# A change to a kernel

A Trainium2 kernel in raw Bass. Each change is traced through the code before it is run; then its result is given, and at the end why.

## The inputs

From the reference program:

~~~python
kernel_name = 'mk_gnn_preln_d4_gnn_r16_3c1c4b'
~~~

The reference program's inputs, by name, type and shape:

~~~text
x: float32 [3125, 128]
src: int32 [100000]
dst: int32 [100000]
edge_type_16: int32 [100000]
edge_weight: float32 [100000]
L0_gnn_W1: float32 [128, 128]
L0_gnn_a_src1: float32 [4, 32]
L0_gnn_a_dst1: float32 [4, 32]
L0_gnn_b1: float32 [128]
L0_gnn_W2: float32 [128, 128]
L0_gnn_a_src2: float32 [4, 32]
L0_gnn_a_dst2: float32 [4, 32]
L0_gnn_b2: float32 [128]
L1_gnn_weights: float32 [4, 128, 128]
L2_gnn_Wself1: float32 [128, 128]
L2_gnn_Wneigh1: float32 [128, 128]
L2_gnn_b1: float32 [128]
L2_gnn_Wself2: float32 [128, 128]
L2_gnn_Wneigh2: float32 [128, 128]
L2_gnn_b2: float32 [128]
L2_gnn_Wself3: float32 [128, 128]
L2_gnn_Wneigh3: float32 [128, 128]
L2_gnn_b3: float32 [128]
L2_gnn_Wskip1: float32 [128, 128]
L2_gnn_Wskip2: float32 [128, 128]
L2_gnn_g1: float32 [128]
L2_gnn_beta1: float32 [128]
L2_gnn_g2: float32 [128]
L2_gnn_beta2: float32 [128]
L2_gnn_g3: float32 [128]
L2_gnn_beta3: float32 [128]
L2_gnn_a1: float32 []
L2_gnn_a2: float32 []
L2_gnn_a3: float32 []
L3_gnn_edge_emb_W: float32 [16, 32]
L3_gnn_msg_W: float32 [128, 160]
L3_gnn_msg_b: float32 [128]
L3_gnn_upd_W: float32 [128, 128]
L3_gnn_upd_b: float32 [128]
L3_gnn_ln_g: float32 [128]
L3_gnn_ln_b: float32 [128]
~~~

## The kernel

This version passes the check below. Parts that the changes do not touch are left out, as marked.

~~~python
from contextlib import ExitStack
import concourse.bass as bass
from concourse import mybir
F32 = mybir.dt.float32
BF16 = mybir.dt.bfloat16
I32 = mybir.dt.int32
ALU = mybir.AluOpType
ACT = mybir.ActivationFunctionType
AX = mybir.AxisListType
N = 3125
D = 128
E = 100000
HEADS = 4
HC = D // HEADS
TYPES = 16
TP = 128
NT = 25
CH = 7
CW = 448
NP = CH * CW
TL = NP - (NT - 1) * TP
XL = N - (NT - 1) * TP
TS = N // NT
EC = 784
# ... lines 25 to 31 stand in the diff
class Order:
    def __init__(self, eng, sem):
        self.eng, self.sem, self.n, self.off = eng, sem, 0, 0
# ... lines 35 to 38 left out
    def add(self, ins):
# ... lines 40 to 43 left out
def sweep(eng, n, body):
    def at(t):
# ... lines 46 to 53 left out
def steps(eng, g, body, order=None, ordered=0, slots=2):
    turns = EC // g // slots
    for i in range(slots):
        body(i, i, i < 2)
    start = order.n if order else 0
    with eng.Fori(1, turns) as i:
        for u in range(slots):
            if order:
                order.off = (i - 1) * (slots * ordered)
            body(i * slots + u, u, False)
    if order:
        assert order.n == start + slots * ordered
        order.n, order.off = start + slots * ordered * (turns - 1), 0
def group(i, g):
    return slice(g * i, g * i + g) if isinstance(i, int) else bass.ds(i * g, g)
class EdgeSteps:
    def __init__(self, g, areas, dt, upto, ones, loaded, rows, eq_done, summed, targets, copied, added):
        self.g, self.upto, self.ones = g, upto, ones
        self.loaded, self.rows, self.eq_done, self.summed = loaded, rows, eq_done, summed
        self.targets, self.copied, self.added = targets, copied, added
        n, d = g * g * TP, g * TP
        size = n + 2 * d
        self.words = size if dt == F32 else (size + 1) // 2
        self.eq, self.diagonal, self.eqd = [], [], []
        for a in areas:
            a = a[:, 0:self.words] if dt == F32 else a[:, 0:self.words].bitcast(dt)
            self.eq.append(a[:, 0:n].rearrange("p (b n) -> p b n", b=g))
            self.diagonal.append(a[:, 0:n + d].rearrange("p (b n) -> p b n", b=g)[:, :, 0:TP])
            self.eqd.append(a[:, n + d:n + 2 * d].rearrange("p (b n) -> p b n", b=g))
def graph_layers(nc, x, src, dst, etype, eweight, W1, as1, ad1, b1, W2, as2, ad2, b2, LW,
# ... lines 84 to 86 left out
    with ExitStack() as ctx:
        def sb(name, shape, dt=F32):
            return ctx.enter_context(nc.sbuf_tensor(name, shape, dt))
        sems = {}
        def S(name):
            if name not in sems:
                sems[name] = ctx.enter_context(nc.semaphore(name))
            return sems[name]
        count_d = nc.dram_tensor("edge_count", [NP * NP + JUNK, 1], F32).ap()
# ... lines 96 to 103 stand in the diff
        X, Dinv, H, Sf, Df, P0, P1, P2, P3 = (arr(k) for k in range(9))
        seg = fm[0:TP, 5 * NP:9 * NP].rearrange("p (h n) -> p h n", h=HEADS)
        tiles = sb("tiles", [128, 3 * NP])
        A = [tiles[0:TP, s * NP:(s + 1) * NP] for s in range(3)]
        NM = sb("node_major", [TP, NT, D])
        hs = sb("stationary_tile", [TP, 3, D])
        edges = sb("edges", [TP, 3, EC], I32)
        srcI, dstI, typeI = (edges[:, k, :] for k in range(3))
# ... lines 112 to 121 left out
        def col(name):
            if name not in col_at:
                col_at[name] = len(col_at)
                assert len(col_at) <= 64
            return cols[:, col_at[name]:col_at[name] + 1]
        s8 = sb("s8", [TP, NT * HEADS])
        s2 = sb("s2", [TP, NT * HEADS])
        s1 = sb("s1", [TP, NT * HEADS])
# ... lines 130 to 137 stand in the diff
              for s in range(3)]
        smaxD = tiles[0:TP, 0:NT * D]
        accs = tiles[:, 8256:8256 + 2 * CW].rearrange("p (g n) -> p g n", g=2)
# ... lines 141 to 147 stand in the diff
        upto_b = sb("upto_b", [TP, TP], BF16)
        ones_b = sb("ones_b", [TP, 2], BF16)
# ... lines 150 to 159 stand in the diff
        jk = sb("junk_step", [TP, 2, GB])
# ... lines 161 to 176 stand in the diff
        SIN = [H, Df, Sf]
        NM_ATT, NM_V, NM_S, NM_MSG, NM_LAST = [1, 2], [3, 4, 5], [6, 7, 8], 9, 10
        SEG_ALL = [HEADS * NT * (k + 1) + 3 * HEADS for k in range(2)]
        BIG = ctx.enter_context(nc.psum_tensor("BIG", [128, CH, 512], F32))
# ... lines 181 to 186 stand in the diff
        ROWS = [(k, h) for k in range(2) for h in range(HEADS)]
        ROWS_AT = {0: ROWS[0:2], 22: ROWS[2:5], 23: ROWS[5:8]}
        def ch(a):
# ... lines 190 to 204 left out
        for n, _ in loads:
            mat(n)
        asel, adel, selA, selB, denA, denB = (mat(n) for n in ("asel", "adel", "selA", "selB", "denA", "denB"))
        pick = sb("pick", [128, HEADS, TP])
        weT = sb("weT", [32, D])
        type_part = sb("type_part", [TYPES, D])
# ... lines 211 to 214 left out
        def _(sp):
            full = (NT - 1) * TP
            sp.dma_start(NM[:, 0:NT - 1, :], x[0:full, :].rearrange("(t p) n -> p t n", p=TP)).then_inc(S("x_loaded"), 16)
            sp.dma_start(NM[0:XL, NT - 1, :], x[full:, :]).then_inc(S("x_loaded"), 16)
            sp.wait_ge(S("zero_tile"), 1)
            for m, flat, sem in ((count_m, count_d, "count_cleared"), (weight_m, weight_d, "weight_cleared")):
                with sp.Fori(0, NT - 1) as t:
# ... lines 222 to 230 stand in the diff
                        sp.wait_ge(S("seg_step"), t * HEADS + (HEADS * NT * k + HEADS))
                    else:
                        sp.wait_ge(S("tile_free"), t + (NT * (k - 2) + 1))
                    n = rows_of(t)
                    sp.dma_start(A[s][0:n, :], matrix[bass.ds(t * TP, TP), :] if not isinstance(t, int)
                                 else matrix[t * TP:t * TP + n, :]).then_inc(S(f"tile_in{s}"), 16)
                sweep(sp, k, body)
            def attention(layer):
                for q in range(CH):
                    base = 25 * (CH * layer + q)
                    def body(t, s, turn):
                        sp.wait_ge(S("w_made"), t + (base + 1))
                        n = rows_of(t)
                        rows_t = bass.ds(t * TP, TP) if not isinstance(t, int) else slice(t * TP, t * TP + n)
# ... lines 245 to 251 stand in the diff
                if layer:
                    sp.wait_ge(S("attended"), 1 * CH)
                stream(count_m, k)
                k += 1
                sp.wait_ge(S("seg_step"), SEG_ALL[layer])
                attention(layer)
            sp.wait_ge(S("attended"), 2 * CH)
            sp.wait_ge(S("weights_added"), 16 * EC)
            for j in range(3):
                stream(weight_m, k)
                k += 1
# ... lines 263 to 275 stand in the diff
        @block.gpsimd
        def _(pool):
            o = Order(pool, S("pool_order"))
            o(nc.gpsimd.memset(A[0], 0.0))
            pool.nop().then_inc(S("zero_tile"), 1)
# ... lines 281 to 285 left out
            pool.nop().then_inc(S("pads_made"), 1)
# ... lines 287 to 297 left out
            o(nc.gpsimd.affine_select(out=ident, in_=ident, compare_op=ALU.not_equal, fill=1.0,
                                      base=0, pattern=[[-1, 128]], channel_multiplier=1))
            o(nc.gpsimd.affine_select(out=upto[:, :], in_=upto[:, :], compare_op=ALU.is_ge, fill=0.0, base=0,
                                      pattern=[[1, TP]], channel_multiplier=-1))
# ... lines 302 to 307 left out
            for g, (sel, den) in enumerate(((selA, denA), (selB, denB))):
                for e in range(2):
                    f = slice(64 * g + HC * e, 64 * g + HC * e + HC)
# ... lines 311 to 317 stand in the diff
                pool.wait_ge(S("edge_targets"), i + 1)
                pool.wait_ge(S("edge_sums"), i + 1)
                if not (first and s == 0):
                    pool.wait_ge(S("counts_added"), i * (16 * GB))
                pool.nop(nofuse=True)
                for a in range(GB):
                    nc.gpsimd.indirect_dma_start(
                        out=count_d, out_offset=bass.IndirectOffsetOnAxis(ap=idx[:, s, a:a + 1], axis=0),
                        in_=vs[:, s, a, 3:4], in_offset=None, bounds_check=NP * NP + JUNK - 1,
                        compute_op=ALU.add).then_inc(S("counts_added"), 16)
            steps(pool, GB, scatter)
            pool.wait_ge(S("counts_added"), 16 * EC)
            pool.nop().then_inc(S("count_done"), 1)
            pool.wait_ge(S("weight_cleared"), 16 * (NT + 1))
            def scatter_weights(i, s, first):
                o(nc.gpsimd.tensor_copy(wvs[:, s, :], wsum[:, group(i, GB)]))
                o(nc.gpsimd.tensor_copy(wis[:, s, :], widx[:, group(i, GB)]))
                if not (first and s == 0):
                    pool.wait_ge(S("weights_added"), i * (16 * GB))
                pool.nop(nofuse=True)
                for a in range(GB):
                    nc.gpsimd.indirect_dma_start(
                        out=weight_d, out_offset=bass.IndirectOffsetOnAxis(ap=wis[:, s, a:a + 1], axis=0),
# ... lines 341 to 378 stand in the diff
            pe.nop().then_inc(S("hp_free"), 3)
            def mm(out_ap, lhsT, rhs, start=True, stop=True):
                return nc.tensor.matmul(out_ap, lhsT, rhs, start=start, stop=stop)
            def product(terms, ready, done, by_chunk=None):
                for sem, v in ready:
                    pe.wait_ge(S(sem), v)
                for b in range(CH):
                    if by_chunk:
                        pe.wait_ge(S(by_chunk[0]), by_chunk[1] + b + 1)
                    for j, (w, a) in enumerate(terms):
                        last = mm(big[:, b, :], w, chunk(a, b), j == 0, j == len(terms) - 1)
                    last.then_inc(S(done), 1)
# ... lines 391 to 393 left out
            def to_node_major(a, ready, strided=False):
                for sem, v in ready:
                    pe.wait_ge(S(sem), v)
                for t in range(NT):
                    n = TS if strided else rows_of(t)
                    nodes = slice(t, N, NT) if strided else slice(t * TP, t * TP + n)
                    last = nc.tensor.transpose(bigT[0:n, t, :], a[:, nodes], ident)
                last.then_inc(S("turned"), 1)
            def to_feature_major(ready):
                for sem, v in ready:
                    pe.wait_ge(S(sem), v)
                for t in range(NT):
                    n = TP if t < NT - 1 else XL
                    last = nc.tensor.transpose(BIG[:, t // 4, (t % 4) * TP:(t % 4) * TP + n], NM[0:n, t, :], ident[0:n, 0:n])
                last.then_inc(S("fm_turned"), 1)
            def key_rows(i, s, e):
                pe.wait_ge(S(e.loaded), i + 1)
                for a in range(e.g):
                    last = nc.tensor.transpose(turned_keys[s][:, a, :],
                                               ks[:, s, a:a + 1].to_broadcast([TP, TP]), ident[0:TP, 0:TP])
                last.then_inc(S(e.rows), 1)
            def count_equal(i, s, first, e):
                pe.wait_ge(S(e.eq_done), i * (e.g + 1) + (e.g + 1))
                if not first:
                    pe.wait_ge(S(e.copied), i - 1)
                    pe.wait_ge(S(e.targets), i - 1)
                for a in range(e.g):
                    mm(counted[s][:, a:a + 1], e.eqd[s][:, a, :], e.ones)
            def sum_values(s, e, value, width):
                for a in range(e.g):
                    for b in range(a + 1):
                        last = mm(BIG[0:TP, 4 + s, a * width:(a + 1) * width], e.eq[s][:, b, a * TP:(a + 1) * TP],
                                  value(b), b == 0, b == a)
                last.then_inc(S(e.summed), 1)
            def edge_results_read(e):
                n = EC // e.g
                pe.wait_ge(S(e.targets), n)
                pe.wait_ge(S(e.copied), n)
                pe.wait_ge(S(e.eq_done), (e.g + 1) * (n + 1))
            def aggregate(j):
                k = 2 + j
                def body(t, s, turn):
                    pe.wait_ge(S(f"tile_in{s}"), (turn + 1) * 16)
                    pe.wait_ge(S("hs_ready"), t + (25 * j + 1))
                    first, stop = isinstance(t, int) and t == 0, isinstance(t, int) and t == NT - 1
                    n = rows_of(t)
                    for b in range(CH):
                        last = mm(big[:, b, :], hs[0:n, s, :], A[s][0:n, b * CW:(b + 1) * CW], first, stop)
# ... lines 442 to 445 left out
            for layer in range(2):
# ... lines 447 to 458 left out
                if layer == 0:
# ... lines 460 to 467 left out
                    def degree(t, s, turn):
                        pe.wait_ge(S(f"tile_in{s}"), (turn + 1) * 16)
                        first, stop = isinstance(t, int) and t == 0, isinstance(t, int) and t == NT - 1
                        n = rows_of(t)
                        for b in range(CH):
                            last = mm(big[:, b, :], ones_m[0:n, :], A[s][0:n, b * CW:(b + 1) * CW], first, stop)
# ... lines 474 to 478 left out
                for t in range(NT):
# ... lines 480 to 482 left out
                    for h in range(HEADS):
                        last = nc.tensor.transpose(BIG[0:n, t % CH, h * TP:(h + 1) * TP],
# ... lines 485 to 487 left out
                for t in range(NT):
                    n = rows_of(t)
                    last = nc.tensor.transpose(BIG[:, t // 4, (t % 4) * TP:(t % 4) * TP + n],
# ... lines 491 to 498 left out
                def place(q):
# ... lines 500 to 509 left out
                for q in range(CH):
                    base = 25 * (CH * layer + q)
                    def body(t, s, turn):
                        if isinstance(t, int) and q + 1 < CH:
                            make_rows(q + 1, ROWS_AT.get(t, []))
                        pe.wait_ge(S("hp_made"), t * 2 + (2 * base + 2))
                        pe.wait_ge(S("w_made"), t + (base + 4))
                        first, stop = isinstance(t, int) and t == 0, isinstance(t, int) and t == NT - 1
                        n = rows_of(t)
                        for h in range(HEADS):
                            g, e = h // 2, h % 2
                            last = mm(att_sum[q % 2][g], hp[s][0:n, g, e * 128:(e + 1) * 128], U[s][0:n, h, :],
                                      first and e == 0, stop and e == 1)
                        last.then_inc(S("hp_free"), 1)
# ... lines 524 to 529 left out
            nc.tensor.transpose(SM[:, 0:128], mat("msgx"), ident)
            nc.tensor.transpose(SM[:, 128:256], mat("updW"), ident)
            nc.tensor.transpose(SM[0:32, 256:384], msge[:, :], ident)
# ... lines 533 to 538 stand in the diff
            product([(mat(f"LW{k}"), V[k]) for k in range(4)], [("v_ready", 4)], "lanczos_out")
            layer_norm(2)
            pe.wait_ge(S("w_copied"), 1)
            mm(SM[0:TYPES, 0:D], embT[:, :], weT[:, :], True, False)
            mm(SM[0:TYPES, 0:D], ones_m[0:1, 0:TYPES], msgb_row[:, :], False, True).then_inc(S("types_made"), 1)
            for j in range(3):
# ... lines 545 to 549 left out
                product([(mat(f"Wself{j + 1}"), SIN[j]), (mat(f"Wneigh{j + 1}"), P0)], [], "sage_out",
                        ("sage_agg", CH * j))
                layer_norm(3 + j)
# ... lines 553 to 575 stand in the diff
        @block.scalar
        def _(act):
            o = Order(act, S("act_order"))
            A_ = nc.scalar.activation
            turned = [0]
            def copy_nm(others=0, strided=False):
# ... lines 582 to 588 left out
                act.nop().then_inc(S("nm_ready"), 1)
            def layer_norm(k):
                for b in range(CH):
                    act.wait_ge(S("ln_cen"), CH * k + b + 1)
                    A_(chunk(LN[k][3], b), chunk(LN[k][1], b), ACT.Square).then_inc(S("ln_square"), 1)
# ... lines 594 to 629 left out
            for layer in range(2):
# ... lines 631 to 636 left out
                if layer == 0:
                    act.wait_ge(S("keys_made"), 1)
                    def load_key(i, s):
                        A_(ks[:, s, :], keyF[:, group(i, GB)], ACT.Copy).then_inc(S("edge_keys"), 1)
# ... lines 641 to 688 left out
                for q in range(CH):
                    base = 25 * (CH * layer + q)
                    def body(t, s, turn):
# ... lines 692 to 697 left out
                        for h in range(HEADS):
# ... lines 699 to 701 left out
                            A_(U[s][0:n, h, :], U[s][0:n, h, :], ACT.Exp, bias=sc).then_inc(S("exp_made"), 1)
# ... lines 703 to 710 left out
                for q in range(CH):
                    A_(chunk(P3, q), chunk(P3, q), ACT.Exp, scale=-1.0).then_inc(S("att_inverse"), 1)
# ... lines 713 to 718 left out
            A_(col("t1"), col("t0"), ACT.Sqrt).then_inc(S("norm2_root"), 1)
            for j in range(3):
                copy_nm()
                copy_slots(j)
                if j == 0:
                    act.wait_ge(S("w_turned"), 1)
                    o(A_(asel, SM[:, 0:128], ACT.Copy))
                    o(A_(adel, SM[:, 128:256], ACT.Copy))
                    o(A_(weT[:, :], SM[0:32, 256:384], ACT.Copy))
                    o(A_(embT[:, :], SM[0:32, 384:384 + TYPES], ACT.Copy))
                    act.nop().then_inc(S("w_copied"), 1)
                act.wait_ge(S("norm2"), j + 2)
                A_(col("t1"), col("t0"), ACT.Sqrt).then_inc(S("norm2_root"), 1)
            layer_norm(2)
            for j in range(3):
                copy_nm()
                copy_slots(3 + j)
                if j == 0:
                    act.wait_ge(S("types_made"), 1)
                    A_(type_part[:, :], SM[0:TYPES, 0:D], ACT.Copy).then_inc(S("types_copied"), 1)
                for b in range(CH):
                    act.wait_ge(S("sage_out"), CH * j + b + 1)
                    A_(chunk(P1, b), big[:, b, :], ACT.Identity, bias=col(f"sb{j + 1}")).then_inc(S("ln_in"), 1)
# ... lines 742 to 773 stand in the diff
        def _(dve):
            v = nc.vector
            o = Order(dve, S("dve_order"))
            dve.nop().then_inc(S("seg_step"), 3 * HEADS)
            dve.nop().then_inc(S("w_made"), 3)
            def signal(name):
                dve.nop().then_inc(S(name), 1)
# ... lines 781 to 786 left out
            def layer_norm(k, relu_to=None):
                src_arr, cen, dev, _ = LN[k]
                for b in range(CH):
                    dve.wait_ge(S("ln_mean"), CH * k + b + 1)
                    v.tensor_tensor(chunk(cen, b), chunk(src_arr, b), big[:, b, :], ALU.subtract).then_inc(S("ln_cen"), 1)
                for b in range(CH):
                    dve.wait_ge(S("ln_scale"), CH * k + b + 1)
                    if relu_to is not None:
                        ins = v.scalar_tensor_tensor(chunk(relu_to, b), chunk(cen, b), 0.0, chunk(dev, b), ALU.max, ALU.mult)
                    else:
                        ins = v.tensor_tensor(chunk(cen, b), chunk(cen, b), chunk(dev, b), ALU.mult)
# ... lines 798 to 811 left out
            def edge_steps(e):
                def equal(i, s, reused):
                    dve.wait_ge(S(e.rows), i + 1)
                    if reused:
                        dve.wait_ge(S(e.summed), i - 1)
                    for b in range(e.g):
                        v.tensor_scalar(e.eq[s][:, b, b * TP:].rearrange("p (a n) -> p a n", n=TP),
                                        turned_keys[s][:, b:e.g, :], ks[:, s, b:b + 1], None,
                                        ALU.is_equal, ALU.add, accum_out=same[:, s, b:b + 1]).then_inc(S(e.eq_done), 1)
                    dve.wait_ge(S(e.eq_done), i * (e.g + 1) + e.g)
                    v.tensor_tensor(e.eqd[s], e.diagonal[s], e.upto[:, :].unsqueeze(1).to_broadcast([TP, e.g, TP]),
                                    ALU.mult).then_inc(S(e.eq_done), 1)
                def body(i, s, first):
                    equal(i + 1, 1 - s, not (first and s == 0))
                    dve.wait_ge(S(e.summed), i + 1)
                    at = group(i, e.g)
                    o(v.tensor_tensor(jk[:, s, 0:e.g], same[:, s, 0:e.g], counted[s][:, 0:e.g], ALU.subtract))
                    if e is build_s:
                        o(v.scalar_tensor_tensor(junkW[:, at], jk[:, s, 0:e.g], 1.0, junkW[:, at], ALU.min, ALU.mult))
                        o(v.tensor_tensor(widx[:, at], junkW[:, at], keyW[:, at], ALU.add))
                        dve.wait_ge(S(e.copied), i + 1)
                        o(v.tensor_reduce(wsum[:, at], vs[:, s, :, 0:3], AX.X, ALU.add))
                    o(v.scalar_tensor_tensor(jk[:, s, 0:e.g], jk[:, s, 0:e.g], 1.0, junkD[:, at], ALU.min, ALU.mult))
                    if not first:
                        dve.wait_ge(S(e.added), i * (16 * e.g) - 16 * e.g)
# ... lines 837 to 846 stand in the diff
                signal("gat_sel")
                dve.wait_ge(S("turned"), 2 * layer + 1)
                for n, t in ((TP, slice(0, NT - 1)), (TL, slice(NT - 1, NT))):
# ... lines 850 to 854 left out
                if layer == 0:
                    o(v.tensor_copy(junk_f[:, :], junk_i[:, :]))
                    dve.wait_ge(S("weights_loaded"), 16 * len(EDGE_ROWS))
                    for a in (keyF, wF):
# ... lines 859 to 868 stand in the diff
                            o(v.tensor_tensor(wF, wF, w3[:, :, k], ALU.subtract))
                    signal("keys_made")
                    edge_steps(build_s)
                    dve.wait_ge(S("edge_keys"), EC // GB + 2)
                    dve.wait_ge(S("edge_values"), EC // GB + 2)
                    dve.wait_ge(S("count_done"), 1)
                def body(t, s, turn):
                    dve.wait_ge(S("mask_made"), t + (NT * layer + 1))
                    n = rows_of(t)
                    for h in range(HEADS):
                        if isinstance(t, int) and t == 0:
                            v.tensor_scalar(seg[:, h, :], A[s], s1[:, h:h + 1], None, ALU.subtract).then_inc(S("seg_step"), 1)
# ... lines 881 to 884 left out
                        v.scalar_tensor_tensor(seg[0:n, h, :], A[s][0:n, :], sc, seg[0:n, h, :], ALU.subtract, ALU.min).then_inc(S("seg_step"), 1)
# ... lines 886 to 929 left out
                for q in range(CH):
                    n = CH * layer + q
                    base = NT * n
                    def body(t, s, turn):
# ... lines 934 to 941 left out
                        v.scalar_tensor_tensor(U[s][0:nr], U[s][0:nr], 1.0, B[s][0:nr, :].unsqueeze(1).to_broadcast([nr, HEADS, CW]),
                                               ALU.min, ALU.mult).then_inc(S("w_made"), 1)
# ... lines 944 to 950 left out
                for q in range(CH):
                    dve.wait_ge(S("att_inverse"), CH * layer + q + 1)
                    v.tensor_tensor(chunk(P1, q), chunk(P2, q), chunk(P3, q), ALU.mult).then_inc(S("att_scaled"), 1)
# ... lines 954 to 958 left out
            square_sum(H, H, "t0")
            o(v.tensor_scalar(col("t0"), col("t0"), 1e-12, None, ALU.max))
            signal("norm2")
            dve.wait_ge(S("norm2_root"), 1)
# ... lines 963 to 968 stand in the diff
                o(v.tensor_scalar(col("alpha"), col("alpha"), -1.0, None, ALU.mult))
                o(v.scalar_tensor_tensor(ch(P1), ch(V[j]), col("alpha"), big, ALU.mult, ALU.add))
                signal("agg_read")
# ... lines 972 to 980 left out
            for b in range(CH):
                dve.wait_ge(S("lanczos_out"), b + 1)
                v.scalar_tensor_tensor(chunk(X, b), big[:, b, :], 0.0, chunk(X, b), ALU.max, ALU.add).then_inc(S("ln_in"), 1)
            layer_norm(2, H)
            dve.wait_ge(S("degree_inverse"), 1)
            for j in range(3):
# ... lines 987 to 995 left out
                for b in range(CH):
                    v.tensor_tensor(chunk(P0, b), big[:, b, :], chunk(Dinv, b), ALU.mult).then_inc(S("sage_agg"), 1)
                layer_norm(3 + j)
                o(v.tensor_scalar(P2, P2, col(f"g{j + 1}"), col(f"beta{j + 1}"), ALU.mult, ALU.add))
                o(v.tensor_scalar(P3, P2, 0.0, col(f"a{j + 1}"), ALU.min, ALU.mult))
                o(v.scalar_tensor_tensor((Sf, Df, P2)[j], P2, 0.0, P3, ALU.max, ALU.add))
# ... lines 1002 to 1023 stand in the diff
            for b in range(CH):
                dve.wait_ge(S("upd_out"), b + 1)
                v.scalar_tensor_tensor(chunk(P1, b), big[:, b, :], col("updb"), chunk(H, b), ALU.add, ALU.add).then_inc(S("ln_in"), 1)
# ... lines 1027 to 1054 left out
~~~

## The check

Each version is built for the chip and then run in the instruction-level simulator with its race detector on. The run must end, and the outputs must be finite and agree with the reference within bounds. A version can fail by a data race, a semaphore race, a deadlock, NaN or inf, wrong values, a read of memory that it has not written, or a refusal by the build. The simulator fills memory that was never written with NaN and refuses most reads of bytes that still belong to an earlier tile.

## Change 1, to the kernel above

~~~diff
--- before.py
+++ after.py
@@ -25,7 +25,11 @@
 EL = E - (TP - 1) * EC
 GB, GM = 8, 2
 JUNK = GB * TP
+NCH = 808
+TURNS = NCH // (4 * GM)
+TW, TN = 112, 28
 ABSENT = 1e30
+assert TW * TN == NP and NCH % (4 * GM) == 0 and NCH >= EC + NT - 1
 assert TS * NT == N and 0 < XL <= TL <= TP and 0 < EL <= EC and EC % (2 * GB) == 0 and EC % (4 * GM) == 0 and NT == 1 + 3 * 7 + 3
 def rows_of(t):
     return TL if isinstance(t, int) and t == NT - 1 else TP
@@ -96,8 +100,8 @@
         weight_d = nc.dram_tensor("edge_weight_sum", [NP * NP + JUNK, 1], F32).ap()
         count_m = count_d[0:NP * NP, :].rearrange("(n d) o -> n (d o)", d=NP)
         weight_m = weight_d[0:NP * NP, :].rearrange("(n d) o -> n (d o)", d=NP)
-        table_d = nc.dram_tensor("message_table", [TYPES * N, D], F32).ap()
-        agg_d = nc.dram_tensor("message_sum", [NP + JUNK, D], F32).ap()
+        table_d = nc.dram_tensor("message_table", [TYPES * NP, D], F32).ap()
+        rec_d = nc.dram_tensor("sorted_edges", [TP * NCH, 2], I32).ap()
         fm = sb("feature_major", [128, 9 * NP])
         def arr(k):
             return fm[:, k * NP:(k + 1) * NP]
@@ -130,8 +134,8 @@
         smax = sb("smax", [TP, NT, HEADS])
         ident, mean_m, ones_m, block_m = mat("ident"), mat("mean"), mat("ones"), mat("block")
         zeros = sb("zeros", [TP, 512])[:, :]
-        junk_i = sb("junk_i", [TP, 2 * GB], I32)
-        junk_f = sb("junk_f", [TP, 2 * GB])
+        junk_i = sb("junk_i", [TP, GB], I32)
+        junk_f = sb("junk_f", [TP, GB])
         U = [tiles[0:TP, s * 1792:(s + 1) * 1792].rearrange("p (h n) -> p h n", h=HEADS) for s in range(3)]
         B = [tiles[0:TP, 5376 + s * CW:5376 + (s + 1) * CW] for s in range(3)]
         hp = [tiles[0:TP, 6720 + s * 512:6720 + (s + 1) * 512].rearrange("p (g n) -> p g n", g=2)
@@ -141,7 +145,6 @@
         rows = fm[0:TP, 3 * NP:3 * NP + 4 * 1792].rearrange("p (s k h n) -> p s k h n", s=2, k=2, h=HEADS)
         e0, ecp = 5 * NP, EC + 2 * GB
         keyF, junkD, wF, keyW, junkW = (fm[0:TP, e0 + k * ecp:e0 + (k + 1) * ecp] for k in range(5))
-        gidx = wF.bitcast(I32)
         e1 = e0 + 5 * ecp
         w3 = fm[0:TP, e1:e1 + 3 * ecp // 2].bitcast(BF16).rearrange("p (c k) -> p c k", k=3)
         upto = sb("upto", [TP, TP])
@@ -150,10 +153,6 @@
         build_s = EdgeSteps(GB, [fm[0:TP, e1 + 3 * ecp // 2:9 * NP], tiles[0:TP, NP:3 * NP]], BF16, upto_b,
                             ones_b[:, 0:1], "edge_keys", "edge_rows", "edge_eq", "edge_summed", "edge_targets",
                             "edge_sums", "counts_added")
-        msg_s = EdgeSteps(GM, [fm[0:TP, e1 + s * 8 * GM * TP:9 * NP] for s in range(2)], F32, upto,
-                          ones_m[0:TP, 0:1], "msg_keys", "msg_rows", "msg_eq", "msg_summed", "msg_targets",
-                          "msg_sums", "messages_added")
-        assert msg_s.words <= 8 * GM * TP
         ks = sb("key_slot", [TP, 2, GB])
         ws = sb("value_slot", [TP, 2, GB, 4], BF16)
         vs = sb("sum_slot", [TP, 2, GB, 4])
@@ -161,16 +160,27 @@
         idx = sb("target", [TP, 2, GB], I32)
         same = sb("same_key", [TP, 2, GB])
         gs = sb("gather_index", [TP, 4, GM], I32)
-        wsum = sb("weight_sums", [TP, EC])
-        widx = sb("weight_targets", [TP, EC], I32)
+        wrec = sb("weights_then_records", [TP, 2 * NCH])
+        wsum, widx = wrec[:, 0:EC], wrec[:, NCH:NCH + EC].bitcast(I32)
+        rec = wrec[:, :].bitcast(I32).rearrange("p (c k) -> p c k", k=2)
         wvs = sb("weight_slot", [TP, 2, GB])
         wis = sb("weight_target_slot", [TP, 2, GB], I32)
-        TR = fm[0:TS, 3 * NP:3 * NP + TYPES * D].rearrange("p (k n) -> p k n", k=TYPES)
-        tab = [a.rearrange("p (t n) -> p t n", t=NT)
-               for a in (tiles[0:TS, 0:NT * D], tiles[0:TS, NT * D:2 * NT * D], fm[0:TS, 9 * NP - NT * D:9 * NP])]
-        assert e1 + 16 * GM * TP <= 9 * NP - NT * D
-        msg = tiles[0:TP, 0:4 * GM * D].rearrange("p (s b n) -> p s b n", s=4, b=GM)
-        summed = tiles[0:TP, 4 * GM * D:6 * GM * D].rearrange("p (s b n) -> p s b n", s=2, b=GM)
+        place_slot = sb("place_slot", [TP, 2, GB], I32)
+        rec_slot = sb("record_slot", [TP, 2, GB, 2], I32)
+        totals, prefix, chunks, starts = (sb(f"bucket_{n}", [TP, NT]) for n in ("totals", "prefix", "chunks", "starts"))
+        chunks_i = sb("bucket_chunks_i", [TP, NT], I32)
+        tile_at = sb("tile_of_chunk", [1, NCH], I32)
+        lane_row = sb("lane_row", [TP, TP])
+        bucket, mark, count, place = (fm[0:TP, 5 * NP + k * EC:5 * NP + (k + 1) * EC] for k in range(4))
+        lane = edges[:, :, :].rearrange("p k c -> p (k c)")[:, 0:NCH].bitcast(F32)
+        TR = fm[0:TW, 3 * NP:3 * NP + TYPES * D].rearrange("p (k n) -> p k n", k=TYPES)
+        tab = [a.rearrange("p (t n) -> p t n", t=TN)
+               for a in (tiles[0:TW, 0:TN * D], tiles[0:TW, TN * D:2 * TN * D], fm[0:TW, 9 * NP - TN * D:9 * NP])]
+        msg_x = fm[0:TW, 5 * NP:5 * NP + TN * D].rearrange("p (t n) -> p t n", t=TN)
+        hot = tiles[0:TP, 2 * TN * D:2 * TN * D + 4 * GM * TP].rearrange("p (s b n) -> p s b n", s=4, b=GM)
+        m0 = 2 * TN * D + 4 * GM * TP
+        msg = tiles[0:TP, m0:m0 + 4 * GM * D].rearrange("p (s b n) -> p s b n", s=4, b=GM)
+        assert m0 + 4 * GM * D <= 3 * NP
         LN = [(X, Sf, Df, Df), (X, P2, P3, P3), (X, P2, P3, P3), (P1, P2, P3, P3), (P1, P2, P3, P3),
               (P1, P2, P3, P3), (X, P2, P3, P3), (P1, P2, P3, P3)]
         V = [H, Sf, Df, P0]
@@ -181,6 +191,7 @@
         SM = ctx.enter_context(nc.psum_tensor("SM", [128, 512], F32))
         big = BIG[:, :, 0:CW]
         bigT = BIG[:, :, :].rearrange("p b (q n) -> p (b q) n", n=128)
+        flat = BIG[:, :, :].rearrange("p b n -> p (b n)")
         turned_keys = [bigT[0:TP, 8 * s:8 * s + 8, 0:TP] for s in range(2)]
         counted = [BIG[0:TP, 6, 0:GB], SM[0:TP, 0:GB]]
         att_sum = [[BIG[:, 0, 0:CW], BIG[:, 1, 0:CW]], [BIG[:, 6, 0:CW], SM[:, 0:CW]]]
@@ -222,9 +233,7 @@
                     sp.dma_start(m[bass.ds(t * TP, TP), :], A[0]).then_inc(S(sem), 16)
                 sp.dma_start(m[full:, :], A[0][0:TL, :]).then_inc(S(sem), 16)
                 sp.dma_start(flat[NP * NP:, :].rearrange("(p o) n -> p (o n)", p=TP), A[0][:, 0:GB]).then_inc(S(sem), 16)
-            for k in range(0, NP + JUNK, TP):
-                n = min(TP, NP + JUNK - k)
-                sp.dma_start(agg_d[k:k + n, :], A[0][0:n, 0:D]).then_inc(S("sums_cleared"), 16)
+            sp.dma_start(rec_d.rearrange("(p c) k -> p (c k)", p=TP), A[0][:, 0:2 * NCH].bitcast(I32)).then_inc(S("records_cleared"), 16)
             def stream(matrix, k):
                 def body(t, s, turn):
                     if k < 2:
@@ -245,7 +254,7 @@
                         sp.dma_start(B[s][0:n, :], count_m[rows_t, q * CW:(q + 1) * CW]).then_inc(S(f"block_in{s}"), 16)
                     sweep(sp, CH * layer + q, body)
             sp.wait_ge(S("weight_cleared"), 16 * (NT + 1))
-            sp.wait_ge(S("sums_cleared"), 16 * ((NP + JUNK + TP - 1) // TP))
+            sp.wait_ge(S("records_cleared"), 16)
             sp.wait_ge(S("count_done"), 1)
             k = 0
             for layer in range(2):
@@ -263,13 +272,13 @@
             for j in range(3):
                 stream(count_m, k)
                 k += 1
+            for s in range(2):
+                sp.wait_ge(S(f"records_sorted{s}"), 8 * EC)
+            sp.dma_start(wrec[:, :].bitcast(I32), rec_d.rearrange("(p c) k -> p (c k)", p=TP)).then_inc(S("records_loaded"), 16)
             for j in range(TYPES):
                 sp.wait_ge(S("table_made"), j + 1)
-                sp.dma_start(table_d[j * N:(j + 1) * N, :].rearrange("(p t) n -> p t n", p=TS),
+                sp.dma_start(table_d[j * NP:(j + 1) * NP, :].rearrange("(p t) n -> p t n", p=TW),
                              tab[j % 3]).then_inc(S(f"table_out{j % 3}"), 16)
-            sp.wait_ge(S("messages_done"), 1)
-            sp.dma_start(NM[:, 0:NT - 1, :], agg_d[0:full, :].rearrange("(t p) n -> p t n", p=TP)).then_inc(S("agg_loaded"), 16)
-            sp.dma_start(NM[0:XL, NT - 1, :], agg_d[full:N, :]).then_inc(S("agg_loaded"), 16)
             sp.wait_ge(S("nm_ready"), NM_LAST)
             sp.dma_start(out.rearrange("(p t) n -> p t n", p=TS), NM[0:TS, :, :]).then_inc(S("out_written"), 16)
             sp.wait_ge(S("out_written"), 16)
@@ -311,7 +320,6 @@
                     o(nc.gpsimd.tensor_copy(sel[64 * e:64 * e + HC, f], ident[64 * e:64 * e + HC, 64 * e:64 * e + HC]))
                     o(nc.gpsimd.memset(den[64 * e + HC:64 * e + HC + 1, f], 1.0))
             o(nc.gpsimd.iota(junk_i[:, 0:GB], pattern=[[TP, GB]], base=NP * NP, channel_multiplier=1))
-            o(nc.gpsimd.iota(junk_i[:, GB:2 * GB], pattern=[[TP, GB]], base=NP, channel_multiplier=1))
             pool.nop().then_inc(S("consts_made"), 1)
             pool.wait_ge(S("count_cleared"), 16 * (NT + 1))
             def scatter(i, s, first):
@@ -341,38 +349,37 @@
                         in_=wvs[:, s, a:a + 1], in_offset=None, bounds_check=NP * NP + JUNK - 1,
                         compute_op=ALU.add).then_inc(S("weights_added"), 16)
             steps(pool, GB, scatter_weights, o, 2)
-            pool.wait_ge(S("sums_cleared"), 16 * ((NP + JUNK + TP - 1) // TP))
+            pool.wait_ge(S("weights_added"), 16 * EC)
+            pool.wait_ge(S("records_cleared"), 16)
+            pool.wait_ge(S("places_made"), 1)
+            def sort_edges(i, s, first):
+                if not first:
+                    pool.wait_ge(S(f"records_sorted{s}"), i * (8 * GB) - 8 * GB * s)
+                    pool.nop(nofuse=True)
+                o(nc.gpsimd.tensor_copy(place_slot[:, s, :], dstI[:, group(i, GB)]))
+                o(nc.gpsimd.tensor_copy(rec_slot[:, s, :, :], edges[:, 0:3:2, group(i, GB)].rearrange("p k c -> p c k")))
+                pool.nop(nofuse=True)
+                for a in range(GB):
+                    nc.gpsimd.indirect_dma_start(
+                        out=rec_d, out_offset=bass.IndirectOffsetOnAxis(ap=place_slot[:, s, a:a + 1], axis=0),
+                        in_=rec_slot[:, s, a, :], in_offset=None, bounds_check=TP * NCH - 1).then_inc(S(f"records_sorted{s}"), 16)
+            steps(pool, GB, sort_edges, o, 2)
             for s in range(3):
                 pool.wait_ge(S(f"table_out{s}"), 16 * ((TYPES + 2 - s) // 3))
-            def gather(i, s):
+            def gather(s):
                 for a in range(GM):
                     nc.gpsimd.indirect_dma_start(
                         out=msg[:, s, a, :], out_offset=None, in_=table_d,
                         in_offset=bass.IndirectOffsetOnAxis(ap=gs[:, s, a:a + 1], axis=0)).then_inc(S(f"gathered{s}"), 16)
-            pool.wait_ge(S("gather_index"), 2)
-            gather(0, 0)
-            gather(1, 1)
-            def messages(i, s, first):
-                pool.wait_ge(S("gather_index"), i + 3)
-                if not first:
-                    pool.wait_ge(S("msg_summed"), i - 1)
-                pool.nop(nofuse=True)
-                gather(i + 2, (s + 2) % 4)
-                pool.wait_ge(S("msg_targets"), i + 1)
-                pool.wait_ge(S("msg_sums"), i + 1)
-                if not (first and s == 0):
-                    pool.wait_ge(S("messages_added"), i * (16 * GM))
-                pool.nop(nofuse=True)
-                for a in range(GM):
-                    nc.gpsimd.indirect_dma_start(
-                        out=agg_d, out_offset=bass.IndirectOffsetOnAxis(ap=idx[:, s % 2, a:a + 1], axis=0),
-                        in_=summed[:, s % 2, a, :], in_offset=None, bounds_check=NP + JUNK - 1,
-                        compute_op=ALU.add).then_inc(S("messages_added"), 16)
-            steps(pool, GM, messages, slots=4)
-            pool.wait_ge(S("messages_added"), 16 * EC)
-            for s in range(2):
-                pool.wait_ge(S(f"gathered{s}"), 16 * GM * (EC // GM // 4 + 1))
-            pool.nop().then_inc(S("messages_done"), 1)
+            for s in range(4):
+                pool.wait_ge(S("gather_index"), s + 1)
+                gather(s)
+            with pool.Fori(1, TURNS) as i:
+                for s in range(4):
+                    pool.wait_ge(S("gather_index"), i * 4 + (s + 1))
+                    pool.wait_ge(S("messages_summed"), i * 4 + (s - 3))
+                    pool.nop(nofuse=True)
+                    gather(s)
         @block.tensor
         def _(pe):
             pe.nop().then_inc(S("tile_free"), 3)
@@ -533,6 +540,10 @@
             nc.tensor.transpose(SM[0:32, 384:384 + TYPES], emb[:, :], ident[0:TYPES, 0:TYPES]).then_inc(S("w_turned"), 1)
             for j in range(3):
                 to_node_major(V[j], [("v_ready", j + 1)])
+                if j == 0:
+                    pe.wait_ge(S("bucket_totals"), 1)
+                    mm(SM[:, 448:448 + NT], upto[:, :], totals[:, :])
+                    mm(SM[:, 480:480 + NT], ones_m, totals[:, :]).then_inc(S("bucket_sums"), 1)
                 pe.wait_ge(S("nm_ready"), NM_V[j])
                 aggregate(j)
                 pe.wait_ge(S("agg_read"), j + 1)
@@ -553,23 +564,28 @@
             layer_norm(6)
             pe.wait_ge(S("h3_ready"), 1)
             pe.wait_ge(S("types_copied"), 1)
-            for t in range(NT):
-                last = mm(bigT[0:TS, t, :], H[:, t:N:NT], asel)
+            for t in range(TN):
+                last = mm(bigT[0:TW, t, :], H[:, t:NP:TN], asel)
             last.then_inc(S("msg_x"), 1)
             pe.wait_ge(S("nm_ready"), NM_MSG)
             for k in range(TYPES):
-                last = mm(bigT[0:TS, k, :], ident[0:TYPES, k:k + 1].to_broadcast([TYPES, TS]), type_part[:, :])
+                last = mm(bigT[0:TW, k, :], ident[0:TYPES, k:k + 1].to_broadcast([TYPES, TW]), type_part[:, :])
             last.then_inc(S("msg_t"), 1)
             pe.wait_ge(S("table_types_copied"), 1)
-            key_rows(0, 0, msg_s)
-            def messages(i, s, first):
-                key_rows(i + 1, 1 - s % 2, msg_s)
-                count_equal(i, s % 2, first, msg_s)
-                pe.wait_ge(S(f"gathered{s}"), i * (4 * GM) + (16 * GM - 4 * GM * s))
-                sum_values(s % 2, msg_s, lambda b: msg[:, s, b, :], D)
-            steps(pe, GM, messages, slots=4)
-            edge_results_read(msg_s)
-            to_feature_major([("agg_loaded", 32)])
+            for b in range(CH):
+                nc.tensor.matmul(BIG[:, b, :], zeros[:, 0:D], zeros, start=True, stop=False, skip_group_check=True)
+            pe.wait_ge(S("tiles_made"), 1)
+            with pe.Fori(0, TURNS) as i:
+                _, at = nc.values_load_multi_w_load_instructions(
+                    tile_at[0:1, group(i, 4 * GM)], engines=[mybir.EngineType.PE], min_val=0, max_val=(NT - 1) * TP,
+                    skip_runtime_bounds_check_because="a count of at most 24 bucket starts, times 128")
+                for s in range(4):
+                    pe.wait_ge(S(f"gathered{s}"), i * (16 * GM) + 16 * GM)
+                    pe.wait_ge(S("lanes_made"), i * 4 + (s + 1))
+                    for a in range(GM):
+                        last = nc.tensor.matmul(flat[:, bass.ds(at[s * GM + a], TP)], msg[:, s, a, :], hot[:, s, a, :],
+                                                start=False, stop=False, skip_group_check=True)
+                    last.then_inc(S("messages_summed"), 1)
             product([(adel, P0)], [("agg_scaled", 1)], "upd_out")
             layer_norm(7)
             to_node_major(X, [("x_final", 1)], strided=True)
@@ -742,32 +758,22 @@
                 layer_norm(3 + j)
             layer_norm(6)
             act.wait_ge(S("msg_x"), 1)
-            o(A_(NM[0:TS, :, :], bigT[0:TS, 0:NT, :], ACT.Copy))
+            o(A_(msg_x, bigT[0:TW, :, :], ACT.Copy))
             act.nop().then_inc(S("nm_ready"), 1)
             act.wait_ge(S("msg_t"), 1)
-            A_(TR, bigT[0:TS, 0:TYPES, :], ACT.Copy).then_inc(S("table_types_copied"), 1)
+            A_(TR, bigT[0:TW, 0:TYPES, :], ACT.Copy).then_inc(S("table_types_copied"), 1)
             for k in range(TYPES):
                 act.wait_ge(S("table_sum"), k + 1)
                 A_(tab[k % 3], tab[k % 3], ACT.Relu).then_inc(S("table_made"), 1)
-            act.wait_ge(S("dst_made"), 1)
+            act.wait_ge(S("records_loaded"), 16)
             def index_slot(i, s):
-                A_(gs[:, s, :], gidx[:, group(i, GM)], ACT.Copy).then_inc(S("gather_index"), 1)
-            for i in range(4):
-                index_slot(i, i)
-            def load_key(i, s):
-                A_(ks[:, s, 0:GM], keyF[:, group(i, GM)], ACT.Copy).then_inc(S("msg_keys"), 1)
-            load_key(0, 0)
-            load_key(1, 1)
-            def messages(i, s, first):
-                act.wait_ge(S("msg_eq"), i * (GM + 1) + GM)
-                load_key(i + 2, s % 2)
-                act.wait_ge(S(f"gathered{s}"), i * (4 * GM) + (16 * GM - 4 * GM * s))
-                index_slot(i + 4, s)
-                act.wait_ge(S("msg_summed"), i + 1)
-                if not first:
-                    act.wait_ge(S("messages_added"), i * (16 * GM) - 16 * GM)
-                A_(summed[:, s % 2, :, :], BIG[0:TP, 4 + s % 2, 0:GM * D].rearrange("p (a n) -> p a n", a=GM), ACT.Copy).then_inc(S("msg_sums"), 1)
-            steps(act, GM, messages, slots=4)
+                A_(gs[:, s, :], rec[:, group(i, GM), 0], ACT.Copy).then_inc(S("gather_index"), 1)
+            for s in range(4):
+                index_slot(s, s)
+            with act.Fori(0, TURNS - 1) as i:
+                for s in range(4):
+                    act.wait_ge(S(f"gathered{s}"), i * (16 * GM) + 16 * GM)
+                    index_slot(i * 4 + (s + 4), s)
             layer_norm(7)
             copy_nm(strided=True)
         @block.vector
@@ -837,10 +843,53 @@
                     v.tensor_tensor(idx[:, s, 0:e.g], jk[:, s, 0:e.g], keyF[:, at], ALU.add).then_inc(S(e.targets), 1)
                 equal(0, 0, False)
                 steps(dve, e.g, body, o, 5 if e is build_s else 2)
-            def junk_steps(g, at, junk=junkD, key=keyF):
+            def junk_steps(g, junk, key):
                 for a in range(g):
                     cut = slice(a, EC, g)
-                    o(v.tensor_scalar(junk[:, cut], key[:, cut], -1.0, junk_f[:, at + a:at + a + 1], ALU.mult, ALU.add))
+                    o(v.tensor_scalar(junk[:, cut], key[:, cut], -1.0, junk_f[:, a:a + 1], ALU.mult, ALU.add))
+            def rank_edges():
+                one = ones_m[:, 0:1].to_broadcast([TP, EC])
+                mark_i = mark.bitcast(I32)
+                o(v.tensor_scalar(mark_i, dstI, 7, None, ALU.logical_shift_right))
+                o(v.tensor_copy(bucket, mark_i))
+                for b in range(NT):
+                    o(v.tensor_scalar(mark, bucket, float(b), None, ALU.is_equal, ALU.add, accum_out=totals[:, b:b + 1]))
+                signal("bucket_totals")
+                dve.wait_ge(S("bucket_sums"), 1)
+                o(v.tensor_tensor(prefix[:, :], SM[:, 448:448 + NT], totals[:, :], ALU.subtract))
+                o(v.tensor_scalar(chunks_i[:, :], SM[:, 480:480 + NT], float(TP - 1), None, ALU.add))
+                o(v.tensor_scalar(chunks_i[:, :], chunks_i[:, :], 7, None, ALU.logical_shift_right))
+                o(v.tensor_copy(chunks[:, :], chunks_i[:, :]))
+                o(v.tensor_tensor_scan(starts[:, :], ones_m[:, 0:1].to_broadcast([TP, NT]), chunks[:, :], 0.0, ALU.mult, ALU.add))
+                o(v.tensor_tensor(starts[:, :], starts[:, :], chunks[:, :], ALU.subtract))
+                o(v.scalar_tensor_tensor(prefix[:, :], starts[:, :], float(TP), prefix[:, :], ALU.mult, ALU.add))
+                o(v.tensor_scalar(prefix[:, :], prefix[:, :], -1.0, None, ALU.add))
+                for b in range(NT):
+                    o(v.tensor_scalar(mark, bucket, float(b), None, ALU.is_equal))
+                    o(v.tensor_tensor_scan(count, one, mark, prefix[:, b:b + 1], ALU.mult, ALU.add))
+                    if b == 0:
+                        o(v.tensor_tensor(place, mark, count, ALU.mult))
+                    else:
+                        o(v.tensor_tensor(mark, mark, count, ALU.mult))
+                        o(v.tensor_tensor(place, place, mark, ALU.add))
+                o(v.scalar_tensor_tensor(srcI, typeI, float(NP), srcI, ALU.mult, ALU.add))
+                o(v.scalar_tensor_tensor(typeI, bucket, -float(TP), dstI, ALU.mult, ALU.add))
+                o(v.tensor_scalar(typeI, typeI, 1.0, None, ALU.add))
+                o(v.tensor_copy(dstI, place))
+                o(v.tensor_scalar(mark_i, dstI, 7, None, ALU.logical_shift_right))
+                o(v.tensor_scalar(dstI, dstI, TP - 1, None, ALU.bitwise_and))
+                o(v.scalar_tensor_tensor(dstI, dstI, float(NCH), mark_i, ALU.mult, ALU.add))
+                signal("places_made")
+                number, tile = P0[0:1, 0:NCH], P0[0:1, NCH:2 * NCH]
+                one = ones_m[0:1, 0:1].to_broadcast([1, NCH])
+                o(v.tensor_tensor_scan(number, one, one, -1.0, ALU.mult, ALU.add))
+                o(v.tensor_scalar(tile, number, starts[0:1, 1:2], None, ALU.is_ge))
+                for b in range(2, NT):
+                    o(v.scalar_tensor_tensor(tile, number, starts[0:1, b:b + 1], tile, ALU.is_ge, ALU.add))
+                o(v.tensor_scalar(tile_at[:, :], tile, float(TP), None, ALU.mult))
+                one = ones_m[:, 0:1].to_broadcast([TP, TP])
+                o(v.tensor_tensor_scan(lane_row[:, :], one, one, 0.0, ALU.mult, ALU.add))
+                signal("tiles_made")
             for layer in range(2):
                 o(v.tensor_scalar(asel, block_m, col("as1" if layer == 0 else "as2"), None, ALU.mult))
                 o(v.tensor_scalar(adel, block_m, col("ad1" if layer == 0 else "ad2"), None, ALU.mult))
@@ -859,10 +908,10 @@
                         o(v.memset(a[:, EC:], 0.0))
                     o(v.tensor_copy(keyF[:, 0:EC], dstI))
                     o(v.scalar_tensor_tensor(keyF[:, 0:EC], srcI, float(NP), keyF[:, 0:EC], ALU.mult, ALU.add))
-                    junk_steps(GB, 0)
+                    junk_steps(GB, junkD, keyF)
                     o(v.tensor_copy(keyW[:, 0:EC], srcI))
                     o(v.scalar_tensor_tensor(keyW[:, 0:EC], dstI, float(NP), keyW[:, 0:EC], ALU.mult, ALU.add))
-                    junk_steps(GB, 0, junkW, keyW)
+                    junk_steps(GB, junkW, keyW)
                     for k in range(3):
                         o(v.tensor_copy(w3[:, :, k], wF))
                         if k < 2:
@@ -963,6 +1012,7 @@
             o(v.reciprocal(col("t2"), col("t1")))
             o(v.tensor_scalar(H, H, col("t2"), None, ALU.mult))
             signal("v_ready")
+            rank_edges()
             for j in range(3):
                 dve.wait_ge(S("tile_free"), NT * (j + 1) + 3)
                 o(v.tensor_tensor_reduce(ch(P2), big, ch(V[j]), 1.0, 0.0, ALU.mult, ALU.add, col("alpha")))
@@ -1002,22 +1052,25 @@
             add_to_x(P2)
             layer_norm(6, H)
             signal("h3_ready")
-            o(v.tensor_copy(keyF[:, 0:EC], dstI))
-            o(v.memset(keyF[:, EC:], 0.0))
-            junk_steps(GM, GB)
-            o(v.memset(gidx[:, EC:], 0))
-            o(v.scalar_tensor_tensor(gidx[:, 0:EC], typeI, float(N), srcI, ALU.mult, ALU.add))
-            signal("dst_made")
             dve.wait_ge(S("nm_ready"), NM_MSG)
             dve.wait_ge(S("table_types_copied"), 1)
             for k in range(TYPES):
                 if k >= 3:
                     dve.wait_ge(S(f"table_out{k % 3}"), 16 * (k // 3))
-                v.tensor_tensor(tab[k % 3], NM[0:TS, :, :], TR[:, k, :].unsqueeze(1).to_broadcast([TS, NT, D]),
+                v.tensor_tensor(tab[k % 3], msg_x, TR[:, k, :].unsqueeze(1).to_broadcast([TW, TN, D]),
                                 ALU.add).then_inc(S("table_sum"), 1)
-            edge_steps(msg_s)
-            dve.wait_ge(S("msg_keys"), EC // GM + 2)
-            dve.wait_ge(S("fm_turned"), 2)
+            dve.wait_ge(S("records_loaded"), 16)
+            o(v.tensor_copy(lane, rec[:, :, 1]))
+            def lanes(i, s):
+                v.tensor_tensor(hot[:, s, :, :], lane_row[:, :].unsqueeze(1).to_broadcast([TP, GM, TP]),
+                                lane[:, group(i, GM)].unsqueeze(2).to_broadcast([TP, GM, TP]), ALU.is_equal).then_inc(S("lanes_made"), 1)
+            for s in range(4):
+                lanes(s, s)
+            with dve.Fori(1, TURNS) as i:
+                for s in range(4):
+                    dve.wait_ge(S("messages_summed"), i * 4 + (s - 3))
+                    lanes(i * 4 + s, s)
+            dve.wait_ge(S("messages_summed"), 4 * TURNS)
             from_turned(ALU.mult, P0, Dinv)
             o(v.memset(P0[:, N:NP], 0.0))
             signal("agg_scaled")
~~~

### Trace

1. Hunks in order.
 - Constants: NCH=808, TURNS=101, TW=112, TN=28.
 - DRAM: `table_d` gets TYPES*NP rows, `rec_d` [TP*NCH, 2] replaces `agg_d`.
 - `junk_i/junk_f` halve; `gidx` and `msg_s` go.
 - New SBUF: `wrec` (holding `wsum`, `widx`, `rec`), `place_slot`, `rec_slot`, bucket arrays, `tile_at`, `lane_row`; views `lane` on `edges`, `bucket..place` on P0, `msg_x`, `hot`, `msg`.
 - `flat` views BIG.
 - SP: clears and reloads records, writes the wider table.
 - Pool: `sort_edges` and a gather loop.
 - PE: two matmuls into SM 448 and 480, 28 table products, an accumulation loop with register offsets.
 - ACT: `msg_x`, index slots from `rec`.
 - DVE: `rank_edges`, `lanes`.

2. Do the constants hold? 112*28=3136=NP. 808/8=101, and 784+24=808. Chunks number at most floor((100352+25*127)/128)=808, so pads and partial chunks fit.

3. Space. Growth: `wrec` 192 bytes, slots 192, bucket arrays 500, `tile_at` 3232, `lane_row` 512, less 64, so 4564 bytes. A sum over visible buffers (fm 112896, tiles 37632, NM 12800, edges 9408, wrec 6464, some two dozen 512-byte matrices and the small ones) comes near 207300 of about 212992. The matrix list is left out, so the total cannot be closed; nothing printed exceeds the limit.

4. Record clearing: `A[0][:, 0:2 * NCH]` is 1616 of 3136 zeroed words. SP waits `records_cleared` 16 before its first `stream` reuses A[0]; pool waits it before scattering.

5. Rank arithmetic. `upto[p,n]` is kept where n-p>=0, so `mm(..., upto, totals)` gives the inclusive sum over partitions k<=m; subtracting `totals` makes it exclusive. Chunks are (total+127)>>7. `starts` is the scan minus `chunks`. `prefix` becomes 128*start+exclusive-1, and the scan adds 1 at the first marked edge, so places are 0-based and unique. Row = (place&127)*808 + (place>>7): partition, then chunk. `dstI` is shifted into `mark_i` before the AND overwrites it. All values stay below 2^24.

6. Lanes: `typeI` = dst-128*bucket+1, in 1..128; `lane_row` scans to 1..128. An unwritten record is (0,0): it gathers row 0 and matches no lane. `tile` counts starts not above the chunk number, so an empty bucket is skipped and trailing chunks get 24. The greatest offset is 3072, ending at 3200 of 3584, and each 128-wide window stays in one bank.

7. Does P0 have another user during `rank_edges`? Four EC arrays make exactly 3136 words, all P0. `number` and `tile` reuse it after `places_made`, through ordered DVE operations. V[3]=P0 comes only in later Lanczos work. The edge arrays being rewritten have no concurrent printed pool reader: `scatter_weights` copies `wsum` and `widx` only.

8. Does the SM matmul at 448 collide with ACT's copies of SM 0:400? PE order is `w_turned`, `to_node_major(V[0])`, the SM matmuls, then `aggregate(0)`. ACT runs `copy_nm`, `copy_slots(0)`, then the SM copies. `hs` has three slots for 25 tiles, so later slots need `aggregate(0)` to have consumed earlier ones. The waits of `copy_slots` are left out, but the slot reuse implies this order. Matmuls complete in program order, so the SM writes precede those copies.

9. DVE's reads of SM 448 and 480 follow `bucket_sums`. Are they ordered with ACT's later SM reads? No printed semaphore does it. The Trainium skill's PSUM page counts read against read in one bank as a collision if simultaneous. DVE has two short reads immediately after `bucket_sums`, while ACT must first pass about 22 aggregate tiles, each with seven matmuls of 448 columns. Overlap is remote, and no bytes change, so this stays a small residual.

10. Deadlock around the rank? DVE signals `v_ready` before `rank_edges`, letting PE reach `bucket_totals`; PE then raises `bucket_sums`. Neither waits on `places_made`. Pool reaches it after `weights_added` 16*EC; SP reaches the records after its streams. No cycle appears.

11. Sorting waits: i=2,s=0 needs 2*64=128 = eight DMAs of 16. i=3,s=1 needs 192-64=128. The last turn ends at 49*128=6272=8*EC, which SP waits on both semaphores. `wrec` is overwritten only then, after pool's copies of `wsum` and `widx`. Scatters overlap in time, but step 5 gives distinct rows.

12. The loop over 101 turns. Pool at i=1,s=0 waits `gather_index` 5 and `messages_summed` 1, the first use of slot 0. At i=50,s=2 it waits 203 and 199. At i=100,s=3 it waits 404 and 400. ACT refills slot s after `gathered{s}` (i+1)*32, with last i=99 writing group 403. PE waits `gathered{s}` (i+1)*32 and `lanes_made` 4i+s+1; DVE rewrites `hot` after `messages_summed` 4i+s-3. A slot cannot be gathered ahead of its matmul, so no count is met early. DVE finally waits 404, replacing the removed `fm_turned` wait.

13. Accumulation: seven full-bank zero matmuls with `start=True` over 128 partitions set the bits and make the data zero, after `table_types_copied` closes ACT's read of BIG into TR. Later `start=False` matmuls add. Each needs msg [128,128] as stationary and hot [128,128] as moving, giving features by nodes. `flat` at tile*128 is the same layout `to_feature_major` produced, so `from_turned` sees the right columns. The closing read without stop is ordered by the semaphore.

14. Overlaps: tab[0] and tab[1] end at 7168, `hot` is 7168..8192, `msg` 8192..9216, below 9408. `msg_x` is fm 15680..19264, TR 9408..11456, tab[2] from 24640; H and X are untouched. P0 is rewritten last, after all table sums. `lane` overwrites `edges` only after `records_loaded`, hence after pool's copies.

15. Table: `H[:, t:NP:TN]` gives 112 columns, node 28p+t, matching "(p t) n". Pad columns of H pass through `layer_norm(6, H)` over all chunks; the pad setup itself is left out. Could a pad edge pollute a real node? Its lane adds to a column at or above N, and `P0[:, N:NP]` is cleared. `table_out` counts 6, 5, 5 match 16*((TYPES+2-s)//3).

16. Operands: `values_load_multi...` takes eight values after `tiles_made`; shifts and AND run on I32; pool touches no PSUM; the scans have in-quadrant operands. The Trainium skill says nothing on register-held PE output offsets being refused. New names do not rebind one another in printed scopes; `place` in PE is local.

17. No certain fault was found. The riskiest access is the dynamic accumulation into BIG with four-slot reuse, closed by `pool.wait_ge(S("messages_summed"), i * 4 + (s - 3))` and its DVE twin. Residual risks are SBUF space, the unordered SM reads and the parallel scatters. The forecast is a pass.

Verdict before the run: it passes the check (chance of passing: 76 in 100).

### Result

The version failed with a data race.

~~~text
PsumBankConflict: PSUM bank conflict (core 0): Activation READ(SM) and the earlier DVE READ(SM) both use PSUM bank 7, partitions 0-31, and nothing orders them: the earlier instruction is DVE instruction #3683 and engine Activation is only synchronized with DVE instructions through #3681.
Prior Instruction I-13685 : DVE TensorScalarPtr wait:S[dve_order]>=634 out=[dt.int32@bucket_chunks_i_set:[[25, 128], [1, 25]]] in=[dt.float32@SM_set+480:[[512, 128], [1, 25]], 127] op0=AluOpType.add reverse0=False op1=AluOpType.bypass reverse1=False apply_transpose=False is_tensor_scalar_addr=False is_scalar_tensor_tensor=False is_tensor_tensor_scan=False negate_second_output=False  update:S[dve_order]++1
Current Instruction I-9523 : ACT Activation wait:S[w_turned]>=1 out=[dt.float32@consts_set+2560:[[3328, 128], [1, 128]]] in=[dt.float32@SM_set:[[512, 128], [1, 128]], 0, 1, 0] func=ActivationFunctionType.Copy  update:S[act_order]++1
~~~

## Trying a fix

Step 9 found this fault. DVE #3683 is the `chunks_i` read of SM column 480, and Activation I-9523 is the `asel` copy from SM, synchronized only through #3681. Activation needs a signal raised after both DVE reads before it reads bank 7.

~~~diff
--- before.py
+++ after.py
@@ -739,4 +739,5 @@
                 if j == 0:
                     act.wait_ge(S("w_turned"), 1)
+                    act.wait_ge(S("bucket_sums_read"), 1)
                     o(A_(asel, SM[:, 0:128], ACT.Copy))
                     o(A_(adel, SM[:, 128:256], ACT.Copy))
@@ -859,4 +860,5 @@
                 o(v.tensor_tensor(prefix[:, :], SM[:, 448:448 + NT], totals[:, :], ALU.subtract))
                 o(v.tensor_scalar(chunks_i[:, :], SM[:, 480:480 + NT], float(TP - 1), None, ALU.add))
+                signal("bucket_sums_read")
                 o(v.tensor_scalar(chunks_i[:, :], chunks_i[:, :], 7, None, ALU.logical_shift_right))
                 o(v.tensor_copy(chunks[:, :], chunks_i[:, :]))
~~~

The signal follows both SM reads in DVE's ordered chain, and the four Activation copies follow its wait. DVE reaches it needing only `bucket_sums`, which PE raises before `aggregate(0)`, so no cycle of waits appears. One semaphore is added and no memory. The main risk is a later fault hidden so far, in the parallel record scatters or in the accumulation at register offsets; both look sound in the printed code. Chance of passing: 80 in 100.

The patched version passed the check.

The run confirms that the `SM` conflict is gone and that nothing behind it fails the check, though the patched version was not run on a chip. The patch cures the fault and keeps the whole change. The wait gives up only the overlap of Activation's four `SM` copies with DVE's two reads. The signal is a bare `nop`, which marks the reads as finished here only if `Order` makes DVE wait for both reads before the `nop`; the lines of `Order` that would show this are left out. The printed code does not confirm the trace's inference about `copy_slots`, whose lines are left out.

## Why change 1 failed

The rule comes from the Trainium skill's PSUM page: two engines on one bank and quadrant need an order, read against read included. Before the change, no printed DVE instruction read `SM` near these copies, so `w_turned`, which orders PE's transposes before them, was enough. It says nothing about DVE's two new reads of `SM`.

On a chip, colliding reads mostly return wrong data and raise `PSUM_COLLISION`. Whether the two would meet in time was not run: a real hazard, narrow in time.

The trace in hindsight. Step 9 found the exact pair and then dismissed it: "Overlap is remote, and no bytes change, so this stays a small residual." It argued from timing, where the check asks for an order, and the result counts a PSUM bank conflict as a data race. "No bytes change" is also no defence by the page that step cites: colliding readers mostly get wrong data. The printed wait before the copies is `w_turned`, raised before PE even waits for `bucket_totals`, which showed that this wait could not supply the order.

Step 8 closed PE's write against ACT's copies by way of `copy_slots`, whose lines are omitted. The report supports that inference: it has Activation synchronized with DVE through #3681, two instructions before the `chunks_i` read and well past `v_ready`, and the signal printed between them is `bucket_totals`, on which only PE is seen to wait. In the patched version the new wait orders those writes as well, since DVE signals only after `bucket_sums`. Step 17 then ranked the unordered reads as a residual beside SBUF space, though an order known to be missing decides the verdict.

Step 11's "Scatters overlap in time" is harmless as reasoned, since the places are distinct, and the patched version passed with it. Step 3's space doubt is answered: the version was built and simulated.

To carry over. When a change puts another engine's access, a read included, into a PSUM bank and 32-partition quadrant that a second engine also reads or writes, look for a semaphore path between the two accesses; different columns, read-only access or a long expected gap do not replace it.
